# A change to a kernel

A Trainium2 kernel in Tile. Each change is traced through the code before it is run; then its result is given, and at the end why.

## The kernel

This version passes the check below. Parts that the changes do not touch are left out, as marked.

~~~python
import collections
import itertools
import math
from contextlib import ExitStack
import concourse.bass as bass
import concourse.tile as tile
from concourse import mybir
from concourse.bass import ds
from concourse.masks import make_identity
from concourse._compat import with_exitstack
F32 = mybir.dt.float32
BF16 = mybir.dt.bfloat16
F32R = mybir.dt.float32r
F16 = mybir.dt.float16
I32 = mybir.dt.int32
I16 = mybir.dt.int16
AF = mybir.ActivationFunctionType
OP = mybir.AluOpType
AX = mybir.AxisListType
DVE = mybir.EngineType.DVE
SP = mybir.EngineType.SP
ACT = mybir.EngineType.Activation
P = 128
FAR = 16383
LN_EPS = 1e-5
TOP_K = 2
CAPACITY_FACTOR = 1.25
PE = mybir.EngineType.PE
POOL = mybir.EngineType.Pool
# ... lines 30 to 48 left out
):
    nc = tc.nc
    N, D = x.shape
    (E,) = src.shape
    NE, _, FF = w1.shape
    NT = -(-N // P)
    ND = D // P
    NF = FF // P
    NCH = -(-E // P)
    NSB = -(-NCH // P)
    NPAD = NT * P
    NC = -(-NPAD // (2 * P))
    NPR = NC * P
    PK = 2 * NT
    TB = 7
    WP = 5
    WE = 512
# ... lines 66 to 70 left out
    whole = [(0, WE)] * WP
    assert NT % TB == 0 and D == 2 * P and N % 2 == 0 and PK <= P and E >= WE and NC % WP == 0
    NB_T = NT // TB
    QT = 4
    GC = 36
    GE = GC * P
    NQ = 14
    NGT = (NT - 4) * QT // (NQ + QT)
    NDT = NT - NGT
    G0 = NDT - 1 - -(-NGT * NQ // QT)
    GM = -(-GC // NQ)
    assert E >= GE and NQ > QT and G0 >= 2
    const = ctx.enter_context(tc.tile_pool(name="const", bufs=1))
    big = ctx.enter_context(tc.tile_pool(name="big", bufs=1))
    main = ExitStack()
    wide = main.enter_context(tc.tile_pool(name="wide", bufs=1))
    ap = main.enter_context(tc.tile_pool(name="ap", bufs=1))
    slots = main.enter_context(tc.tile_pool(name="slots", bufs=1))
    op2 = main.enter_context(tc.tile_pool(name="oh", bufs=2))
    dram = ctx.enter_context(tc.tile_pool(name="dram", bufs=1, space=bass.MemoryType.DRAM))
    def rows_of(i):
        return min(P, N - i * P)
    def node_rows(i):
        r = rows_of(i)
        return [(0, i * P, r)] + ([(r, 0, P - r)] if r < P else [])
    def bcast_row(pool, v, name, eng):
        t = pool.tile([P, v.shape[0]], F32, name=name)
        eng.dma_start(out=t, in_=v.partition_broadcast(P))
        return t
    NW = NC // WP
    WA = 3
    WN = WP * P
    WT = 2 * WN // P
    HG = 16
    def unit():
        return op2.tile([P, HG * (P + PK) // 2], F32, name="unit")
    assert HG * (P + PK) // 2 >= WP * P * 2 <= TB * D and NB_T % 2 == 1 and WN % P == 0
    SLOT = [0, 1, 2, 3, 4, 6, 5]
    HK = NT // 2
    assert NT == 2 * HK + 1
    dinv = big.tile([P, NT], F32, name="dinv")
    rs = big.tile([P, NT], F32, name="rs")
    sc = big.tile([P, NT], F32, name="sc")
    bad_i = big.tile([P, 1], I32, name="bad_i")
    mean2 = big.tile([P, NT], F32, name="mean2")
    rstd2 = big.tile([P, NT], F32, name="rstd2")
    hs_d = dram.tile([NPAD, D], F32, name="hs_d")
    hl_d = dram.tile([NPAD, 2 * D], F32, name="hl_d")
    tot = big.tile([P, 4], F32, name="tot")
    g_src = big.tile([P, NGT, GC], I32, name="g_src")
    g_dst = big.tile([P, NGT, GC], I32, name="g_dst")
    g_neg = g_dst.bitcast(F32)
    g_first = big.tile([P, NGT], F32, name="g_first")
    g_before = big.tile([P, NGT], F32, name="g_before")
    g_part = big.tile([P, 1], F32, name="g_part")
    deg = big.tile([P, NT], F32, name="deg")
    g_at = big.tile([P, NGT], I32, name="g_at")
    x1_d = dram.tile([NPAD, D], F32, name="x1_d")
    hp2 = [None] * NB_T
    pk_d = dram.tile([NSB * P * P, 2], F32, name="pk_d")
    ident_r = const.tile([P, P], F32R, name="ident_r")
    ident = ident_r.bitcast(F32)
    ident_b = const.tile([P, P], BF16, name="ident_b")
    iota_f = const.tile([P, P], F32, name="iota_f")
    ones = const.tile([P, P], F32, name="ones")
    acc = const.tile([P, D], F32, name="acc")
    back = const.tile([P, NE], F32, name="back")
    iota2 = wide.tile([P, P, 2], BF16, name="iota2")
    keyT = wide.tile([P, NPR], BF16, name="keyT")
    loT = wide.tile([P, NPR], BF16, name="loT")
    early = ap.tile([P, NT * P], F32, name="early", tag="a1")
    room = [0]
    def in_early(words, dtype):
        room[0] += words
        return early[:, room[0] - words : room[0]].bitcast(dtype)
    hk = []
    def h_room(i):
        t = ap.tile([P, NT * P], F32, name="hk", tag=f"a{i}")
        hk.append((i * HK, HK, t[:, : HK * D].rearrange("p (t d) -> p t d", d=D)))
    h_room(0)
    hk2 = wide.tile([P, 1, D], F32, name="hk2")
    def h_at(n, m=1):
        i = min(n // HK, 2)
        return hk[i][2][:, n - i * HK : n - i * HK + m, :]
    order = ExitStack()
    order.enter_context(tc.manual_schedule(engines={PE, DVE, ACT, SP, POOL}))
    with ExitStack() as ph:
        ep = ph.enter_context(tc.tile_pool(name="ep", bufs=1))
        wp = ph.enter_context(tc.tile_pool(name="wp", bufs=1))
        xt_ = ph.enter_context(tc.tile_pool(name="xt_", bufs=2))
        ps_t = ph.enter_context(tc.tile_pool(name="ps_t", bufs=2, space=bass.MemoryType.PSUM))
        ps_h = ph.enter_context(tc.tile_pool(name="ps_h", bufs=2, space=bass.MemoryType.PSUM))
        ps_k = ph.enter_context(tc.tile_pool(name="ps_k", bufs=1, space=bass.MemoryType.PSUM))
        ps_c = ph.enter_context(tc.tile_pool(name="ps_c", bufs=1, space=bass.MemoryType.PSUM))
# ... lines 165 to 167 left out
        edges = slots.tile([P, 2, NSB, P], I32, name="edges", tag="s1")
# ... lines 169 to 188 left out
        def x_room(i):
            if i % 2 == 0:
                x_two[0] = slots.tile([P, 2, TB, D], F32, name="xb", tag=f"s{2 + i // 2}")
            xbs[i] = x_two[0][:, i % 2]
            if i == NB_T - 1:
                xbs[NB_T] = x_two[0][:, 1].rearrange("p t d -> p (t d)")
        def x_load(i, held=False):
            xb = xbs[i]
            if held:
# ... lines 198 to 207 left out
        w_sb = ep.tile([P, ND, D], F32, name="w_sb")
# ... lines 209 to 214 left out
        NG = NW * P
# ... lines 216 to 219 left out
        mean_m = ep.tile([P, P], F32, name="mean_m")
        nc.vector.memset(mean_m, 1.0 / D)
        ones_b = ep.tile([P, 1], BF16, name="ones_b")
        nc.vector.memset(ones_b, 1.0)
        ident_0 = ep.tile([P, P], F32, name="ident_0")
        make_identity(nc, ident_0)
        to_node = ep.tile([P, P // 2, 2], F32, name="to_node")
# ... lines 227 to 230 left out
        q_i = ep.tile([P, NC], I32, name="q_i")
# ... lines 232 to 240 left out
        gi = ep.tile([P, 2 * NGT + 1], I32, name="gi")
# ... lines 242 to 244 left out
        q_f = ep.tile([P, NC], F32, name="q_f")
        nc.vector.tensor_copy(q_f, q_i)
        q_a = ep.tile([P, NC], F32, name="q_a")
        nc.vector.tensor_scalar(q_a, q_f, -1.0, 0.5, op0=OP.mult, op1=OP.add)
        q_n = ep.tile([P, NC], F32, name="q_n")
# ... lines 250 to 258 left out
        base = ep.tile([P, NW, WP], F32, name="base")
# ... lines 260 to 264 left out
        none = ep.tile([P, NC], F32, name="none")
        nc.vector.tensor_scalar(none, q_f, float(N), float(WE), op0=OP.is_ge, op1=OP.mult)
# ... lines 267 to 269 left out
        pw = ps_h.tile([P, 2, D], F32, name="p")
# ... lines 271 to 275 left out
        pcnt = ps_c.tile([P, P], F32, name="pcnt")
        s_f = ep.tile([P, NSB], F32, name="s_f")
# ... lines 278 to 289 left out
        st_f = ep.tile([P, NW], F32, name="st_f")
        st_i = ep.tile([P, NW], I32, name="st_i")
        st_a = ep.tile([P, NW, WP], F32, name="st_a")
# ... lines 293 to 295 left out
        pk = slots.tile([P, NSB, P, 2], F32, name="pk", tag="s0")
# ... lines 297 to 316 left out
        NH = -(-NT // 2)
        def h_step(m, between):
            if m < NH:
                nt = min(2, NT - 2 * m)
                pt = ps_t.tile([P, 2, ND, P], F32, name="pt")
# ... lines 322 to 327 left out
                xT = xt_.tile([P, 2, ND, P], F32, name="xT")
# ... lines 329 to 331 left out
            if m > 0:
                nt, xT = turned.pop(m - 1)
                p = ps_h.tile([P, 2, D], F32, name="p")
# ... lines 335 to 342 left out
        def h_some(n, between=lambda: None):
            for m in itertools.islice(steps, n):
                h_step(m, between)
                n -= 1
            return n == 0
        st = ep.tile([P, NT, 6], F32, name="st")
        def x_stats(i):
            for t in range(TB):
                nc.vector.bn_stats(st[:, i * TB + t, :], xbs[i][:, t, :])
        r_f = ep.tile([P, NC], F32, name="r_f")
        r_i = ep.tile([P, NC], I32, name="r_i")
# ... lines 354 to 407 left out
        ev = slots.tile([P, NW, WT, 2, P // 2], BF16, name="ev", tag=f"s{NB_T - 1}")
        kts, pkts = {}, {}
        def keys(w):
            key = kts[w] = wp.tile([P, WP, P], BF16, name="key")
            s = slice(w * WP, (w + 1) * WP)
            nc.vector.tensor_tensor(
                key, runs[w][:, :, :, 0], q_n[:, s].unsqueeze(2).to_broadcast([P, WP, P]),
                OP.subtract,
            )
        def turn_keys(w):
            key = kts.pop(w)
            lo = runs[w].rearrange("p j e f -> p j (e f)").bitcast(BF16)
            lo = lo.rearrange("p j (e f) -> p j e f", f=4)
            pks = [ps_k.tile([P, WP, P], BF16, name=f"pk{i}") for i in range(2)]
            for j in range(WP):
                nc.tensor.transpose(pks[0][:, j, :], key[:, j, :], ident_b)
            for j in range(WP):
                nc.tensor.transpose(pks[1][:, j, :], lo[:, j, :, 3], ident_b)
            pkts[w] = pks
        def keep_keys(w):
            for v, pk_ in zip((keyT, loT), pkts.pop(w)):
                nc.scalar.copy(
                    v[:, w * WN : (w + 1) * WN].rearrange("s (p j) -> s p j", j=WP),
                    pk_.rearrange("s j p -> s p j"),
                )
        def key_hots(w):
            for k in range(2):
                nc.vector.tensor_scalar(
                    ev[:, w, :, k, :],
                    keyT[:, w * WN : (w + 1) * WN].rearrange("s (t q) -> s t q", q=P // 2),
                    float((k + 1) * NT), None, op0=OP.is_lt,
                )
# ... lines 440 to 442 left out
        dm = ep.tile([P, NT], F32, name="dm")
        va = ep.tile([P, NT], F32, name="va")
        def x_rstd(b0, b1):
            t = slice(b0 * TB, b1 * TB)
            nc.vector.tensor_tensor(dm[:, t], st[:, t, 1], st[:, t, 4], OP.subtract)
            nc.vector.tensor_tensor(va[:, t], st[:, t, 2], st[:, t, 5], OP.add)
            nc.vector.scalar_tensor_tensor(
                dm[:, t], dm[:, t], 0.25, dm[:, t], op0=OP.mult, op1=OP.mult
            )
            nc.vector.scalar_tensor_tensor(
                va[:, t], va[:, t], 1.0 / D, dm[:, t], op0=OP.mult, op1=OP.add
            )
            nc.vector.tensor_scalar(va[:, t], va[:, t], LN_EPS, None, op0=OP.add)
        def x_root(f0, f1):
            t = slice(f0 * TB, f1 * TB)
            nc.scalar.activation(rs[:, t], va[:, t], AF.Sqrt)
        both = ep.tile([P, NT], F32, name="both")
        pdeg, pnode = (pcnt[:, NW + k * NT : NW + (k + 1) * NT] for k in range(2))
        def degrees(w):
            t0, t1 = w * WT, min((w + 1) * WT, NT)
            for n in range(t0, t1):
                nc.tensor.matmul(
                    pdeg[:, n : n + 1], ev[:, w, n - t0].rearrange("s k q -> s (k q)"), ones_b,
                    start=True, stop=True, skip_group_check=True,
                )
        def of_window(w):
            return slice(w * WT, min((w + 1) * WT, NT))
        def keep_both(w):
            nc.scalar.copy(both[:, of_window(w)], pdeg[:, of_window(w)])
        def by_node(w):
            nc.tensor.matmul(
                pnode[:, of_window(w)], to_node.rearrange("p q j -> p (q j)"),
                both[:, of_window(w)], start=True, stop=True, skip_group_check=True,
            )
        def add_own(w):
            nc.vector.tensor_scalar(
                deg[:, of_window(w)], pnode[:, of_window(w)], 1.0, None, op0=OP.add
            )
        def root(w):
            nc.scalar.activation(dinv[:, of_window(w)], deg[:, of_window(w)], AF.Sqrt)
        def scales(w):
            t = of_window(w)
            nc.vector.tensor_tensor(sc[:, t], rs[:, t], dinv[:, t], OP.mult)
            nc.vector.reciprocal(sc[:, t], sc[:, t])
            nc.vector.reciprocal(dinv[:, t], dinv[:, t])
        left = [min(TB, NT - i * TB) for i in range(NB_T)]
        def part_of(n):
            i, t = divmod(n, TB)
            if hp2[i] is None:
                hp2[i] = slots.tile([P, TB, 2, D], F32R, name=f"hp{i}", tag=f"s{SLOT[i]}")
            return i, [hp2[i][:, t, k, :] for k in range(2)], h_at(n)[:, 0, :], sc[:, n : n + 1]
        def high(n):
            _, (hi, _), h, s = part_of(n)
            nc.scalar.activation(hi, h, AF.Copy, scale=s)
        def low(n):
            i, (hi, lo), h, s = part_of(n)
            nc.vector.scalar_tensor_tensor(
                lo, h, s, hi.bitcast(F32), op0=OP.mult, op1=OP.subtract
            )
            left[i] -= 1
            if left[i] == 0:
                nc.sync.dma_start(
                    out=hl_d[i * TB * P : (i + 1) * TB * P, :]
                    .rearrange("(t p) d -> p t d", p=P),
                    in_=hp2[i].rearrange("p t k d -> p t (k d)").bitcast(F32),
                )
        ns = iter(range(NT))
        def some_parts(k):
            for n in itertools.islice(ns, k):
                high(n)
                low(n)
        h_some(2)
        search(0)
        h_some(2)
        x_load(3, True)
        search(1)
        x_stats(0)
# ... lines 520 to 522 left out
        h_some(2)
        x_load(4, True)
        search(3)
        x_stats(2)
# ... lines 527 to 551 left out
        def run(todo):
            for f, *a in todo:
                f(*a)
        lows = []
        late_act[10].append((x_load, 5, True))
        late_act[13].append((x_load, 6, True))
        for m in steps:
            run(pe[m])
# ... lines 560 to 569 left out
    with main:
        b_bc = bcast_row(wide, gnn_b, "b_bc", nc.sync)
        a_bc = bcast_row(wide, prelu_a, "a_bc", nc.sync)
        br_bc = bcast_row(const, br, "br_bc", nc.sync)
        wr_sb = const.tile([P, ND, NE], F32, name="wr_sb")
        nc.sync.dma_start(out=wr_sb, in_=wr.rearrange("(k p) e -> p k e", p=P))
        np_ = main.enter_context(tc.tile_pool(name="np", bufs=3))
        sp_ = main.enter_context(tc.tile_pool(name="sp", bufs=2))
        gp = main.enter_context(tc.tile_pool(name="gp", bufs=6))
        og = main.enter_context(tc.tile_pool(name="og", bufs=2))
        ps_g = main.enter_context(tc.tile_pool(name="ps_g", bufs=1, space=bass.MemoryType.PSUM))
        ps_a = main.enter_context(tc.tile_pool(name="ps_a", bufs=4, space=bass.MemoryType.PSUM))
        ps_o = main.enter_context(tc.tile_pool(name="ps_o", bufs=3, space=bass.MemoryType.PSUM))
        BG = 4
        NBG = P // 2 // BG
        NHG = P // 2 // HG
        NBH = HG // BG
        tiles, pouts, xs, x1s = {}, {}, {}, {}
        def counts(n, b):
            if n >= NDT:
                return
            if b == 0:
                tiles[n] = ap.tile([P, NT, P], F32R, name="a_t", tag=f"a{n % 2}")
            pa = ps_a.tile([P, BG, 2, NT], F32, name="pa")
            for i in range(BG):
                w = n * (P // 2) + b * BG + i
                oh_lo, oh_key = ohs[w // HG]
                q, t = divmod(w % HG, 2)
                nc.tensor.matmul(
                    pa[:, i].rearrange("p j h -> p (j h)"), oh_lo[:, q, :, t],
                    oh_key[:, q, :, t], start=True, stop=True,
                )
            nc.scalar.copy(
# ... lines 603 to 605 left out
        def own(n):
            a = tiles[n][:, n, :]
            nc.vector.tensor_tensor(a, a.bitcast(F32), ident, OP.add)
        def sums(n, h0, h1):
            if h0 == 0:
                pouts[n] = ps_o.tile([P, 2, D], F32, name="po")
            for h in range(h0, h1):
                g = (n + 1 + h) % NT
                nc.tensor.matmul(
                    pouts[n].rearrange("p k d -> p (k d)"), tiles[n][:, g, :],
                    hp2[g // TB][:, g % TB].rearrange("p k d -> p (k d)"),
                    start=(h == 0), stop=(h == NT - 1),
                )
        def load(n, name="xs"):
            xs[n] = np_.tile([P, D], F32, name=name, bufs=3 if name == "xs" else 1)
            for p0, r0, r in node_rows(n):
                nc.sync.dma_start(out=xs[n][p0 : p0 + r, :], in_=x[r0 : r0 + r, :])
        def node(n):
            x1 = sp_.tile([P, D], F32, name="x1")
            x1s[n] = x1
            for k, add in ((0, b_bc), (1, x1)):
                nc.vector.scalar_tensor_tensor(
                    x1, pouts[n][:, k, :], dinv[:, n : n + 1], add, op0=OP.mult, op1=OP.add
                )
            low = sp_.tile([P, D], F32, name="low")
            nc.vector.scalar_tensor_tensor(low, x1, 0.0, a_bc, op0=OP.min, op1=OP.mult)
            nc.vector.scalar_tensor_tensor(x1, x1, 0.0, low, op0=OP.max, op1=OP.add)
            nc.vector.tensor_tensor(x1, x1, xs.pop(n), OP.add)
            nc.sync.dma_start(out=x1_d[n * P : (n + 1) * P, :], in_=x1)
        def stat(n):
            x1 = x1s.pop(n)
            st = np_.tile([P, 6], F32, name="st2")
            mv = np_.tile([P, 2], F32, name="mv2")
            nc.vector.bn_stats(st, x1)
            nc.vector.bn_aggr(mv, st)
            r = rows_of(n)
            nc.vector.tensor_copy(mean2[:r, n : n + 1], mv[:r, 0:1])
            rs = rstd2[:, n : n + 1]
            nc.vector.tensor_scalar(rs[:r], mv[:r, 1:2], LN_EPS, None, op0=OP.add)
            nc.scalar.activation(rs[:r], rs[:r], AF.Sqrt)
            nc.vector.reciprocal(rs[:r], rs[:r])
            nc.vector.scalar_tensor_tensor(
                acc[:r], x1[:r], rs[:r], acc[:r], op0=OP.mult, op1=OP.add
            )
        def g_edges(g):
            if g >= NGT:
                return
            for v, t in ((src, g_src), (dst, g_dst)):
                nc.gpsimd.indirect_dma_start(
                    out=t[:, g, :], out_offset=None, in_=v.rearrange("(e o) -> e o", o=1),
                    in_offset=bass.IndirectOffsetOnAxis(ap=g_at[:, g : g + 1], axis=0),
                )
        def g_less(g):
            if g >= NGT:
                return
            nc.vector.scalar_tensor_tensor(
                g_neg[:, g, :], g_dst[:, g, :], -1.0,
                g_first[:, g : g + 1].to_broadcast([P, GC]), op0=OP.mult, op1=OP.add,
            )
        def g_check():
            least = np_.tile([P, 1], F32, name="least", bufs=1)
            nc.vector.tensor_reduce(least, keyT, AX.X, OP.min)
            nc.vector.tensor_scalar(tot[:, 1:2], least, 0.0, None, op0=OP.is_lt)
            some = sp_.tile([P, D], F32, name="low").bitcast(BF16)[:, : NGT * GC]
# ... lines 670 to 674 left out
            nc.vector.tensor_reduce(tot[:, 2:3], some, AX.X, OP.add)
            nc.vector.tensor_tensor(tot[:, 2:3], tot[:, 3:4], tot[:, 2:3], OP.subtract)
            pt = ps_o.tile([P, 2, D], F32, name="po")[:, 0, :3]
            nc.tensor.matmul(pt, ones, tot[:, :3], start=True, stop=True)
            bad_f = np_.tile([P, 3], F32, name="bad_f", bufs=1)
            nc.vector.tensor_scalar(
# ... lines 681 to 691 left out
        def fetch(n):
            for j in itertools.islice(g_put, n):
                if j < NGT * GC:
                    g_rows[j] = gp.tile([P, 2 * D], F32R, name="rows")
                    nc.gpsimd.indirect_dma_start(
                        out=g_rows[j], out_offset=None, in_=hl_d,
                        in_offset=bass.IndirectOffsetOnAxis(
                            ap=g_src[:, j // GC, j % GC : j % GC + 1], axis=0
                        ),
                    )
        def g_chunks(q):
            g, r = divmod(q, NQ)
            return g, range(r * GC // NQ, (r + 1) * GC // NQ) if 0 <= g < NGT else ()
        def g_hot(q):
            g, chunks = g_chunks(q)
            if not chunks:
                return
            oh = g_hots[q] = og.tile([P, GM, P], F32R, name="oh_g")
            for i, c in enumerate(chunks):
                nc.scalar.activation(oh[:, i, :], iota_f, AF.Abs, bias=g_neg[:, g, c : c + 1])
            oh = oh[:, : len(chunks), :]
            nc.scalar.activation(oh, oh.bitcast(F32), AF.Relu, scale=-1.0, bias=1.0)
        def g_sums(q):
            g, chunks = g_chunks(q)
            if not chunks:
                return
            n = NDT + g
            if chunks[0] == 0:
                pouts[n] = ps_g.tile([P, 2, D], F32, name="pg")
                nc.tensor.matmul(
                    pouts[n].rearrange("p k d -> p (k d)"), ident_r,
                    hp2[n // TB][:, n % TB].rearrange("p k d -> p (k d)"),
                    start=True, stop=False,
                )
            oh = g_hots.pop(q)
            for i, c in enumerate(chunks):
                nc.tensor.matmul(
                    pouts[n].rearrange("p k d -> p (k d)"), oh[:, i, :],
                    g_rows.pop(g * GC + c), start=False, stop=(c == GC - 1),
                )
            fetch(len(chunks))
        for n in range(3):
            load(n)
        def counts_of(n, c):
            for b in range(NBH):
                counts(n, c * NBH + b)
# ... lines 738 to 745 left out
        pto = ps_o.tile([P, 2, D], F32, name="po")
        nc.tensor.matmul(pto[:NT, 0, :P], deg, ones, start=True, stop=True)
        tto = sp_.tile([P, D], F32, name="low")[:, :P]
        nc.scalar.copy(tto[:NT], pto[:NT, 0, :P])
# ... lines 750 to 760 left out
        sums(0, summed, NT - 8)
        nc.tensor.matmul(pto[:, 1, :NGT], tto[:NT], g_before[:NT], start=True, stop=True)
        g_s = sp_.tile([P, D], F32, name="x1")[:, :NGT]
        nc.vector.tensor_tensor(g_s, pto[:, 1, :NGT], g_first, OP.subtract)
        nc.vector.tensor_scalar(g_s, g_s, 0.0, float(E - GE), op0=OP.max, op1=OP.min)
        nc.vector.tensor_scalar(g_at, g_s, g_part, None, op0=OP.add)
# ... lines 767 to 779 left out
        for n in range(1, NDT):
            for c in range(NHG):
# ... lines 782 to 788 left out
                done += NDT - 1
                if since == 0 and NDT <= done < NT:
                    node(done)
                if c == 1 and n > 0:
                    node(n - 1)
                    if n + 2 < NDT:
                        load(n + 2)
                if c == 2:
                    own(n)
                if since == 2 and NDT <= done < NT:
                    stat(done)
                if since == NQ - QT and NDT - 1 <= done < NT - 1:
                    load(done + 1, "xg")
                if c == 3 and n > 0:
                    stat(n - 1)
                g_sums(q)
                if since == 1 and q > 0:
                    g_edges(q // NQ + 3)
                if since == 9 and q > 0:
                    g_less(q // NQ + 3)
            if n == max(G0 - 2, 1):
# ... lines 810 to 817 left out
        if since < 2:
            stat(done)
        stat(NDT - 1)
        order.close()
    TN = 4
    AH = 3
    rest = NT % TN or TN
    groups = [(0, rest)] + [(t0, TN) for t0 in range(rest, NT, TN)]
    late = ctx.enter_context(tc.tile_pool(name="late", bufs=1))
    hp = ctx.enter_context(tc.tile_pool(name="hp", bufs=2))
    xp = ctx.enter_context(tc.tile_pool(name="xp", bufs=AH + 4))
    w1_sb = late.tile([P, TOP_K, ND, FF], F32, name="w1_sb")
    w2_sb = late.tile([P, TOP_K, NF, D], F32, name="w2_sb")
    b1_sb = late.tile([P, TOP_K, NF], F32, name="b1_sb")
    b2_sb = late.tile([P, D], F32, name="b2_sb")
    b2_t = late.tile([P, TOP_K, D], F32, name="b2_t")
    topw = late.tile([P, TOP_K], F32, name="topw")
    topi_i = late.tile([P, TOP_K], I32, name="topi_i")
    b1_r = late.tile([NE * NF, P], F32, name="b1_r")
    b1T = late.tile([P, NE * NF], F32, name="b1T")
    ahead = {}
    def take(i):
        yt = xp.tile([P, TN, D], F32, name="yt")
        xt = xp.tile([P, TN, D], F32, name="xt")
        xT = hp.tile([P, ND, TN * P], F32, name="xT2", bufs=AH + 2)
        ahead[i] = yt, xT, xt
        fill(i)
    def fill(i):
        t0, nt = groups[i]
        nc.sync.dma_start(
            out=ahead[i][2][:, :nt, :],
            in_=x1_d[t0 * P : (t0 + nt) * P, :].rearrange("(t p) d -> p t d", p=P),
        )
    def turn(i, ps_x, eng):
        t0, nt = groups[i]
        yt, xT, xt = ahead[i]
        px = ps_x.tile([P, ND, TN, P], F32, name="px")
        for t in range(nt):
            n = t0 + t
            eng.tensor_scalar(
                yt[:, t, :], xt[:, t, :], mean2[:, n : n + 1], rstd2[:, n : n + 1],
                op0=OP.subtract, op1=OP.mult,
            )
            for k in range(ND):
                nc.tensor.transpose(px[:, k, t, :], yt[:, t, k * P : (k + 1) * P], ident)
        for k in range(ND):
            nc.scalar.copy(xT[:, k, : nt * P], px[:, k, :nt, :].rearrange("p t e -> p (t e)"))
    def biases(i):
        _, nt = groups[i]
        yt, _, xt = ahead[i]
        nc.gpsimd.tensor_tensor(
            yt[:, :nt, :], yt[:, :nt, :], b2_sb.unsqueeze(1).to_broadcast([P, nt, D]), OP.add
        )
        nc.gpsimd.tensor_tensor(
            xt[:, :nt, :], xt[:, :nt, :], beta_bc.unsqueeze(1).to_broadcast([P, nt, D]), OP.add
        )
    with ExitStack() as ph:
        ph.enter_context(tc.manual_schedule(engines={PE, DVE, ACT, SP, POOL}))
        ps_x = ph.enter_context(tc.tile_pool(name="ps_x", bufs=2, space=bass.MemoryType.PSUM))
        nc.scalar.dma_start(out=b1_r, in_=b1.rearrange("e (f p) -> (e f) p", p=P))
        gamma_bc = bcast_row(late, gamma, "gamma_bc", nc.scalar)
        beta_bc = bcast_row(late, beta, "beta_bc", nc.scalar)
        for i in range(AH):
            take(i)
        def route(rp, ps_r, beside, turns):
            junk = rp.tile([P, NT], F32, name="junk")
            mrs = rp.tile([P, 1], F32, name="mrs")
# ... lines 885 to 887 left out
            acc_c = rp.tile([P, D], F32, name="acc_c")
            nc.vector.tensor_scalar(acc_c, acc, mrs, None, op0=OP.subtract)
            pm = ps_r.tile([P, ND], F32, name="pm")
            for k in range(ND):
                nc.tensor.matmul(
                    pm[:, k : k + 1], acc_c[:, k * P : (k + 1) * P], ones[:, 0:1],
                    start=True, stop=True,
                )
            mean_b = rp.tile([P, ND, P], F32, name="mean_b")
            nc.vector.tensor_copy(mean_b, pm.unsqueeze(2).to_broadcast([P, ND, P]))
            plog = ps_r.tile([P, NE], F32, name="plog")
            for k in range(ND):
                nc.tensor.matmul(
                    plog, mean_b[:, k, :], wr_sb[:, k, :], start=(k == 0), stop=(k == ND - 1)
                )
            beside()
            def col(name):
                return rp.tile([P, 1], F32, name=name)
            def row(name):
                return rp.tile([P, NE], F32, name=name)
            neg, ex, rw, m1, s1 = row("neg"), row("ex"), row("rw"), col("m1"), col("s1")
            nc.vector.scalar_tensor_tensor(
                neg, plog, -1.0 / N, br_bc, op0=OP.mult, op1=OP.subtract
            )
            nc.vector.tensor_reduce(m1, neg, AX.X, OP.min)
            nc.scalar.activation(ex, neg, AF.Exp, bias=m1, scale=-1.0, accum_out=s1)
            capacity = float(math.ceil(N * CAPACITY_FACTOR / NE))
            nc.vector.reciprocal(s1, s1)
            nc.vector.tensor_scalar(rw, ex, s1, capacity / N, op0=OP.mult, op1=OP.min)
            m2, m2n, s2 = col("m2"), col("m2n"), col("s2")
            nc.vector.tensor_reduce(m2, rw, AX.X, OP.max)
            nc.vector.tensor_scalar(m2n, m2, -1.0, None, op0=OP.mult)
            nc.scalar.activation(ex, rw, AF.Exp, bias=m2n, accum_out=s2)
            nc.vector.reciprocal(s2, s2)
            nc.vector.tensor_scalar(rw, ex, s2, None, op0=OP.mult)
            turns()
            pick = row("pick")
            first = [col("i0"), col("i1")]
            for k in range(TOP_K):
                nc.vector.tensor_reduce(topw[:, k : k + 1], rw, AX.X, OP.max)
                nc.vector.scalar_tensor_tensor(
# ... lines 929 to 934 left out
                )
                if k + 1 < TOP_K:
                    nc.vector.tensor_scalar(
                        pick, back, first[k], -2.0, op0=OP.is_equal, op1=OP.mult
                    )
                    nc.vector.tensor_tensor(rw, rw, pick, OP.add)
        def weights(col):
            for k, eng, et in ((0, nc.sync, SP), (1, nc.scalar, ACT)):
                e = nc.values_load(
                    topi_i[0:1, k : k + 1], engines=[et], min_val=0, max_val=NE - 1
# ... lines 945 to 948 left out
                eng.dma_start(
                    out=w2_sb[:, k], in_=w2[ds(e, 1)].rearrange("o (c p) f -> p (o c) f", p=P)
                )
                eng.dma_start(
                    out=b2_t[:, k], in_=b2[ds(e, 1)].rearrange("o d -> (o d)").partition_broadcast(P)
                )
            for k in range(TOP_K):
                e = nc.values_load(
                    topi_i[0:1, k : k + 1], engines=[DVE], min_val=0, max_val=NE - 1
                )
                nc.vector.tensor_copy(b1_sb[:, k], b1T[:, ds(e * NF, NF)])
            wn, s3 = col("wn"), col("s3")
            nc.vector.tensor_scalar(wn, topw[:, 0:1], -1.0, None, op0=OP.mult)
            nc.scalar.activation(topw, topw, AF.Exp, bias=wn, accum_out=s3)
            nc.vector.reciprocal(s3, s3)
            nc.vector.tensor_scalar(topw, topw, s3, None, op0=OP.mult)
        def otherwise():
            with tc.For_i(0, bad), ExitStack() as ph:
                fp = ph.enter_context(tc.tile_pool(name="fp", bufs=1))
                ps_f = ph.enter_context(tc.tile_pool(name="ps_f", bufs=1, space=bass.MemoryType.PSUM))
                NCF = E // P
                left = E - NCF * P
                NTF = N // P
                deg_f = fp.tile([P, NT], F32, name="deg_f")
                nc.vector.memset(deg_f, 1.0)
                wf = fp.tile([P, ND, D], F32, name="wf")
                nc.sync.dma_start(out=wf, in_=gnn_w.rearrange("(k p) n -> p k n", p=P))
                bf = bcast_row(fp, gnn_b, "bf", nc.sync)
                af = bcast_row(fp, prelu_a, "af", nc.sync)
                total = fp.tile([P, NT, D], F32, name="total")
                def of_chunk(v, c, pad, name):
                    t = fp.tile([P, 1], I32, name=name)
                    if c is None:
                        nc.vector.memset(t, pad)
                        nc.sync.dma_start(
                            out=t[:left, :], in_=v[NCF * P : E].rearrange("(p o) -> p o", o=1)
                        )
                    else:
                        nc.sync.dma_start(
                            out=t,
                            in_=v[: NCF * P].rearrange("(c p) -> p c", p=P)[:, ds(c, 1)],
                        )
                    return t
                def degrees(c):
                    d_i = of_chunk(dst, c, FAR, "d_i")
                    h_i = fp.tile([P, 1], I32, name="h_i")
                    nc.vector.tensor_scalar(h_i, d_i, 7, None, op0=OP.arith_shift_right)
                    l_i = fp.tile([P, 1], I32, name="l_i")
                    nc.vector.tensor_scalar(l_i, d_i, P - 1, None, op0=OP.bitwise_and)
                    hl_f = fp.tile([P, 2], F32, name="hl_f")
                    nc.vector.tensor_copy(hl_f[:, 0:1], h_i)
                    nc.vector.tensor_copy(hl_f[:, 1:2], l_i)
                    oh_h = fp.tile([P, NT], F32, name="oh_h")
                    nc.vector.tensor_scalar(oh_h, iota_f[:, :NT], hl_f[:, 0:1], None, op0=OP.is_equal)
                    oh_l = fp.tile([P, P], F32, name="oh_l")
                    nc.vector.tensor_scalar(oh_l, iota_f, hl_f[:, 1:2], None, op0=OP.is_equal)
                    pd = ps_f.tile([P, D], F32, name="pg")[:, :NT]
                    nc.tensor.matmul(pd, oh_l, oh_h, start=True, stop=True)
                    nc.vector.tensor_tensor(deg_f, deg_f, pd, OP.add)
                def tile_of(v, t):
                    if t is None:
                        return v[NTF * P : min(N, v.shape[0]), :]
                    return (
                        v[: NTF * P, :].rearrange("(t p) d -> p t d", p=P)[:, ds(t, 1), :]
                        .rearrange("p o d -> p (o d)")
                    )
                def col(v, t):
                    return v[:, NTF:] if t is None else v[:, ds(t, 1)]
                def layernorm_of(v, mean, rstd):
                    st = fp.tile([P, 6], F32, name="st_o")
                    mv = fp.tile([P, 2], F32, name="mv_o")
                    nc.vector.bn_stats(st, v)
                    nc.vector.bn_aggr(mv, st)
                    nc.vector.tensor_copy(mean, mv[:, 0:1])
                    nc.vector.tensor_scalar(rstd, mv[:, 1:2], LN_EPS, None, op0=OP.add)
                    nc.scalar.activation(rstd, rstd, AF.Sqrt)
                    nc.vector.reciprocal(rstd, rstd)
                def x_of(t):
                    xo = fp.tile([P, D], F32, name="xo")
                    if t is None:
                        nc.vector.memset(xo, 0.0)
                        nc.sync.dma_start(out=xo[: N - NTF * P, :], in_=tile_of(x, t))
                    else:
                        nc.sync.dma_start(out=xo, in_=tile_of(x, t))
                    return xo
                def scaled_h(t):
                    xo = x_of(t)
                    mo = fp.tile([P, 1], F32, name="mo")
                    ro = fp.tile([P, 1], F32, name="ro")
                    layernorm_of(xo, mo, ro)
                    nc.vector.tensor_scalar(xo, xo, mo, ro, op0=OP.subtract, op1=OP.mult)
                    pt = ps_f.tile([P, ND, P], F32, name="pt_o")
                    for k in range(ND):
                        nc.tensor.transpose(pt[:, k, :], xo[:, k * P : (k + 1) * P], ident)
                    xT = fp.tile([P, ND, P], F32, name="xT_o")
                    nc.vector.tensor_copy(xT, pt)
                    ph_ = ps_f.tile([P, D], F32, name="pg")
                    for k in range(ND):
                        nc.tensor.matmul(
                            ph_, xT[:, k, :], wf[:, k, :], start=(k == 0), stop=(k == ND - 1)
                        )
                    ho = fp.tile([P, D], F32, name="ho")
# ... lines 1051 to 1055 left out
                    if t is None:
                        nc.sync.dma_start(out=hs_d[NTF * P :, :], in_=ho)
                    else:
                        nc.sync.dma_start(out=tile_of(hs_d, t), in_=ho)
                def messages(c):
                    s_i2 = of_chunk(src, c, 0, "s_i2")
                    d_i2 = of_chunk(dst, c, FAR, "d_i2")
                    g_f = fp.tile([P, D], F32, name="g_f")
# ... lines 1064 to 1067 left out
                    d_f = fp.tile([P, 1], F32, name="d_f")
                    nc.vector.tensor_copy(d_f, d_i2)
                    with tc.For_i(0, NT) as t:
                        oh_d = fp.tile([P, P], F32, name="oh_d")
                        nc.vector.tensor_scalar(oh_d, iota_f, d_f, None, op0=OP.is_equal)
                        nc.vector.tensor_scalar(d_f, d_f, float(P), None, op0=OP.subtract)
                        pg = ps_f.tile([P, D], F32, name="pg")
                        nc.tensor.matmul(pg, oh_d, g_f, start=True, stop=True)
                        at = total[:, ds(t, 1), :].rearrange("p o d -> p (o d)")
                        nc.vector.tensor_tensor(at, at, pg, OP.add)
                def first_out(t):
# ... lines 1079 to 1082 left out
                    vo = fp.tile([P, D], F32, name="vo")
# ... lines 1084 to 1086 left out
                    lo = fp.tile([P, D], F32, name="lo_o")
# ... lines 1088 to 1090 left out
                    mo = fp.tile([P, 1], F32, name="mo2")
                    ro = fp.tile([P, 1], F32, name="ro2")
                    layernorm_of(vo, mo, ro)
                    r = P if t is not None else N - NTF * P
                    nc.vector.tensor_copy(col(mean2, t)[:r], mo[:r])
                    nc.vector.tensor_copy(col(rstd2, t)[:r], ro[:r])
# ... lines 1097 to 1099 left out
                    if t is None:
                        nc.sync.dma_start(out=x1_d[NTF * P :, :], in_=vo)
                    else:
                        nc.sync.dma_start(out=tile_of(x1_d, t), in_=vo)
                def over(n, some, rest_):
                    with tc.For_i(0, n) as i:
                        some(i)
                    if rest_:
                        some(None)
                over(NCF, degrees, left)
                nc.scalar.activation(deg_f, deg_f, AF.Sqrt)
                nc.vector.reciprocal(dinv, deg_f)
                over(NTF, scaled_h, NTF < NT)
                over(NCF, messages, left)
# ... lines 1114 to 1120 left out
        with ExitStack() as once:
            rp = once.enter_context(tc.tile_pool(name="rp", bufs=1))
            ps_r = once.enter_context(
                tc.tile_pool(name="ps_r", bufs=1, space=bass.MemoryType.PSUM)
            )
            dry = rp.tile([P, 1], F32, name="dry")
            nc.scalar.activation(dry, rstd2[:, NDT - 1 : NDT], AF.Exp, scale=0.0)
            def beside():
                pb1 = ps_r.tile([P, NE * NF], F32, name="pb1")
                nc.tensor.transpose(pb1, b1_r, ident[: NE * NF, : NE * NF])
                nc.scalar.copy(b1T, pb1)
            def turns():
                for i in range(AH - 1):
                    turn(i, ps_x, nc.gpsimd)
            route(rp, ps_r, beside, turns)
        otherwise()
        with ExitStack() as once:
            wp = once.enter_context(tc.tile_pool(name="wp", bufs=1))
            weights(lambda name: wp.tile([P, 1], F32, name=name))
            turn(AH - 1, ps_x, nc.gpsimd)
        for k in range(TOP_K):
            wk = topw[:, k : k + 1]
            if k == 0:
                nc.vector.tensor_scalar(b2_sb, b2_t[:, k], wk, None, op0=OP.mult)
            else:
                nc.vector.scalar_tensor_tensor(
                    b2_sb, b2_t[:, k], wk, b2_sb, op0=OP.mult, op1=OP.add
                )
        for k in range(TOP_K):
            nc.vector.tensor_scalar(
                w2_sb[:, k], w2_sb[:, k], topw[:, k : k + 1], None, op0=OP.mult
            )
        for i in range(AH):
            biases(i)
    with ExitStack() as ph:
        ph.enter_context(tc.manual_schedule(engines={PE, DVE, ACT, SP, POOL}))
        op_ = ph.enter_context(tc.tile_pool(name="op", bufs=3))
        ps_x = ph.enter_context(tc.tile_pool(name="ps_y", bufs=1, space=bass.MemoryType.PSUM))
        ps_1 = ph.enter_context(tc.tile_pool(name="ps_1", bufs=3, space=bass.MemoryType.PSUM))
        ps_2 = ph.enter_context(tc.tile_pool(name="ps_2", bufs=3, space=bass.MemoryType.PSUM))
        hTs = {}
        def layer_1(i):
            t0, nt = groups[i]
            cols = min(nt * P, N - t0 * P)
            xT = ahead[i][1]
            hT = hTs[i] = hp.tile([P, TOP_K, NF, TN * P], F32, name="hT")
            for e in range(TOP_K):
                for f in range(NF):
                    p1 = ps_1.tile([P, TN * P], F32, name="p1")
                    for k in range(ND):
                        nc.tensor.matmul(
                            p1[:, :cols], w1_sb[:, e, k, f * P : (f + 1) * P],
                            xT[:, k, :cols], start=(k == 0), stop=(k == ND - 1),
                        )
                    nc.scalar.activation(
                        hT[:, e, f, :cols], p1[:, :cols], AF.Gelu, bias=b1_sb[:, e, f : f + 1]
                    )
        def layer_2(i):
            t0, nt = groups[i]
            yt, _, xt = ahead.pop(i)
            hT = hTs.pop(i)
            st = op_.tile([P, TN, 6], F32, name="st3")
            mv = op_.tile([P, TN, 2], F32, name="mv3")
            rs = op_.tile([P, TN], F32, name="rs3")
            for t in range(nt):
                n = t0 + t
                r = rows_of(n)
                p2 = ps_2.tile([P, D], F32, name="p2")
                for e in range(TOP_K):
                    for f in range(NF):
                        nc.tensor.matmul(
                            p2[:r], hT[:, e, f, t * P : t * P + r], w2_sb[:, e, f, :],
                            start=(e == 0 and f == 0), stop=(e == TOP_K - 1 and f == NF - 1),
                        )
                y = yt[:r, t, :]
                nc.vector.tensor_tensor(y, y, p2[:r], OP.add)
                nc.vector.bn_stats(st[:r, t, :], y)
                nc.vector.bn_aggr(mv[:r, t, :], st[:r, t, :])
                rt = rs[:r, t : t + 1]
                nc.vector.tensor_scalar(rt, mv[:r, t, 1:2], LN_EPS, None, op0=OP.add)
                nc.scalar.activation(rt, rt, AF.Sqrt)
                nc.vector.scalar_tensor_tensor(
                    y, y, mv[:r, t, 0:1], gamma_bc[:r], op0=OP.subtract, op1=OP.mult
                )
                nc.vector.reciprocal(rt, rt)
                nc.vector.scalar_tensor_tensor(
                    y, y, rt, xt[:r, t, :], op0=OP.mult, op1=OP.add
                )
                nc.sync.dma_start(out=out[n * P : n * P + r, :], in_=y)
        take(AH)
        layer_1(0)
        for i in range(len(groups)):
            if i + 1 < len(groups):
                layer_1(i + 1)
            if i + AH < len(groups):
                turn(i + AH, ps_x, nc.vector)
                biases(i + AH)
            if i + AH + 1 < len(groups):
                take(i + AH + 1)
            layer_2(i)
_INS = [
    "x", "src", "dst", "L0_gnn_W", "L0_gnn_b", "L0_gnn_prelu_a", "L0_ffn_Wr", "L0_ffn_br",
    "L0_ffn_W1", "L0_ffn_b1", "L0_ffn_W2", "L0_ffn_b2", "L0_ffn_gamma", "L0_ffn_beta",
]
def kernel(**inputs):
    import numpy as _np
    import concourse.bacc as _bacc
    import concourse.tile as _tile
    from concourse import mybir as _mybir
    from concourse.bass_utils import run_bass_kernel_spmd as _run
    nc = _bacc.Bacc("TRN2", target_bir_lowering=False, num_devices=1)
    arrays, args = {}, []
    for name in _INS:
        a = _np.ascontiguousarray(inputs[name])
        arrays[f"in_{name}_dram"] = a
        args.append(
            nc.dram_tensor(
# ... lines 1238 to 1241 left out
    args.append(
        nc.dram_tensor("out_0_dram", x.shape, _mybir.dt.from_np(x.dtype), kind="ExternalOutput").ap()
# ... lines 1244 to 1246 left out
    r = _run(nc, [arrays], core_ids=[0])
    return r.results[0]["out_0_dram"]
~~~

## The check

Each version is built for the chip and then run in the instruction-level simulator with its race detector on. The run must end, and the outputs must be finite and agree with the reference within bounds. A version can fail by a data race, a semaphore race, a deadlock, NaN or inf, wrong values, a read of memory that it has not written, or a refusal by the build. The simulator fills memory that was never written with NaN and refuses most reads of bytes that still belong to an earlier tile. Tile gives a tile its slot at its first write; tiles of one tag take their slots in the order in which the code first writes them, while other ready work may be reordered; a deadlock over slots is found when the kernel is built.

## Change 1, to the kernel above

~~~diff
--- before.py
+++ after.py
@@ -833,6 +833,7 @@
     b2_t = late.tile([P, TOP_K, D], F32, name="b2_t")
     topw = late.tile([P, TOP_K], F32, name="topw")
     topi_i = late.tile([P, TOP_K], I32, name="topi_i")
+    HF, HD, HT = NF // 2, D // 2, TN // 2
     b1_r = late.tile([NE * NF, P], F32, name="b1_r")
     b1T = late.tile([P, NE * NF], F32, name="b1T")
     ahead = {}
@@ -1158,6 +1159,15 @@
         ps_x = ph.enter_context(tc.tile_pool(name="ps_y", bufs=1, space=bass.MemoryType.PSUM))
         ps_1 = ph.enter_context(tc.tile_pool(name="ps_1", bufs=3, space=bass.MemoryType.PSUM))
         ps_2 = ph.enter_context(tc.tile_pool(name="ps_2", bufs=3, space=bass.MemoryType.PSUM))
+        cp = ph.enter_context(tc.tile_pool(name="cp", bufs=1))
+        w2_t = cp.tile([P, 4, TOP_K, HF, HD], F32, name="w2_t")
+        h_s = cp.tile([P, 4, TOP_K, HF, HT * P], F32, name="h_s")
+        b11, b12 = w2_sb[:, :, :HF, :HD], w2_sb[:, :, :HF, HD:]
+        b21, b22 = w2_sb[:, :, HF:, :HD], w2_sb[:, :, HF:, HD:]
+        for k, p, q in (
+            (0, b12, b11), (1, b22, w2_t[:, 0]), (2, b22, b12), (3, b21, w2_t[:, 1]),
+        ):
+            nc.vector.tensor_tensor(w2_t[:, k], p, q, OP.subtract)
         hTs = {}
         def layer_1(i):
             t0, nt = groups[i]
@@ -1175,6 +1185,35 @@
                     nc.scalar.activation(
                         hT[:, e, f, :cols], p1[:, :cols], AF.Gelu, bias=b1_sb[:, e, f : f + 1]
                     )
+        def quarters(v):
+            c = HT * P
+            return v[:, :, :HF, :c], v[:, :, HF:, :c], v[:, :, :HF, c:], v[:, :, HF:, c:]
+        def combine(i):
+            if groups[i][1] < TN:
+                return
+            a11, a12, a21, a22 = quarters(hTs[i])
+            for k, p, q, op in (
+                (0, a21, a22, OP.add), (1, h_s[:, 0], a11, OP.subtract),
+                (2, a11, a21, OP.subtract), (3, a12, h_s[:, 1], OP.subtract),
+            ):
+                nc.vector.tensor_tensor(h_s[:, k], p, q, op)
+        def norm(i, t, st, mv, rs, yt, xt):
+            n = groups[i][0] + t
+            r = rows_of(n)
+            y = yt[:r, t, :]
+            nc.vector.bn_stats(st[:r, t, :], y)
+            nc.vector.bn_aggr(mv[:r, t, :], st[:r, t, :])
+            rt = rs[:r, t : t + 1]
+            nc.vector.tensor_scalar(rt, mv[:r, t, 1:2], LN_EPS, None, op0=OP.add)
+            nc.scalar.activation(rt, rt, AF.Sqrt)
+            nc.vector.scalar_tensor_tensor(
+                y, y, mv[:r, t, 0:1], gamma_bc[:r], op0=OP.subtract, op1=OP.mult
+            )
+            nc.vector.reciprocal(rt, rt)
+            nc.vector.scalar_tensor_tensor(
+                y, y, rt, xt[:r, t, :], op0=OP.mult, op1=OP.add
+            )
+            nc.sync.dma_start(out=out[n * P : n * P + r, :], in_=y)
         def layer_2(i):
             t0, nt = groups[i]
             yt, _, xt = ahead.pop(i)
@@ -1182,36 +1221,62 @@
             st = op_.tile([P, TN, 6], F32, name="st3")
             mv = op_.tile([P, TN, 2], F32, name="mv3")
             rs = op_.tile([P, TN], F32, name="rs3")
-            for t in range(nt):
-                n = t0 + t
-                r = rows_of(n)
-                p2 = ps_2.tile([P, D], F32, name="p2")
-                for e in range(TOP_K):
-                    for f in range(NF):
-                        nc.tensor.matmul(
-                            p2[:r], hT[:, e, f, t * P : t * P + r], w2_sb[:, e, f, :],
-                            start=(e == 0 and f == 0), stop=(e == TOP_K - 1 and f == NF - 1),
-                        )
-                y = yt[:r, t, :]
-                nc.vector.tensor_tensor(y, y, p2[:r], OP.add)
-                nc.vector.bn_stats(st[:r, t, :], y)
-                nc.vector.bn_aggr(mv[:r, t, :], st[:r, t, :])
-                rt = rs[:r, t : t + 1]
-                nc.vector.tensor_scalar(rt, mv[:r, t, 1:2], LN_EPS, None, op0=OP.add)
-                nc.scalar.activation(rt, rt, AF.Sqrt)
-                nc.vector.scalar_tensor_tensor(
-                    y, y, mv[:r, t, 0:1], gamma_bc[:r], op0=OP.subtract, op1=OP.mult
-                )
-                nc.vector.reciprocal(rt, rt)
-                nc.vector.scalar_tensor_tensor(
-                    y, y, rt, xt[:r, t, :], op0=OP.mult, op1=OP.add
-                )
-                nc.sync.dma_start(out=out[n * P : n * P + r, :], in_=y)
+            of_norm = st, mv, rs, yt, xt
+            if nt < TN:
+                for t in range(nt):
+                    r = rows_of(t0 + t)
+                    p2 = ps_2.tile([P, D], F32, name="p2")
+                    for e in range(TOP_K):
+                        for f in range(NF):
+                            nc.tensor.matmul(
+                                p2[:r], hT[:, e, f, t * P : t * P + r], w2_sb[:, e, f, :],
+                                start=(e == 0 and f == 0),
+                                stop=(e == TOP_K - 1 and f == NF - 1),
+                            )
+                    y = yt[:r, t, :]
+                    nc.vector.tensor_tensor(y, y, p2[:r], OP.add)
+                    norm(i, t, *of_norm)
+                return
+            a11, a12, a21, a22 = quarters(hT)
+            y11, y12 = yt[:, :HT, :HD], yt[:, :HT, HD:]
+            y21, y22 = yt[:, HT:, :HD], yt[:, HT:, HD:]
+            pX, pY, pZ = (ps_2.tile([P, HT, HD], F32, name="p2") for _ in range(3))
+            def product(p, a, b, start):
+                for t in range(HT):
+                    for e in range(TOP_K):
+                        for f in range(HF):
+                            nc.tensor.matmul(
+                                p[:, t], a[:, e, f, t * P : (t + 1) * P], b[:, e, f, :],
+                                start=start and e == 0 and f == 0,
+                                stop=(e == TOP_K - 1 and f == HF - 1),
+                                skip_group_check=True,
+                            )
+            def add(y, p):
+                nc.vector.tensor_tensor(y, y, p, OP.add)
+            product(pX, a11, b11, True)
+            product(pY, h_s[:, 0], w2_t[:, 0], True)
+            add(y11, pX)
+            product(pX, h_s[:, 1], w2_t[:, 1], False)
+            add(y22, pY)
+            product(pZ, a12, b21, True)
+            add(y12, pX)
+            product(pX, h_s[:, 2], w2_t[:, 2], False)
+            add(y11, pZ)
+            product(pY, h_s[:, 3], b22, False)
+            add(y22, pX)
+            product(pX, a22, w2_t[:, 3], False)
+            add(y12, pY)
+            for t in range(HT):
+                norm(i, t, *of_norm)
+            add(y21, pX)
+            for t in range(HT, TN):
+                norm(i, t, *of_norm)
         take(AH)
         layer_1(0)
         for i in range(len(groups)):
             if i + 1 < len(groups):
                 layer_1(i + 1)
+            combine(i)
             if i + AH < len(groups):
                 turn(i + AH, ps_x, nc.vector)
                 biases(i + AH)
~~~

### Trace

1. The diff, in order.
 - `HF, HD, HT = NF // 2, D // 2, TN // 2`: with D = 256 and TN = 4, HD = 128 and HT = 2.
 - Pool `cp`, bufs=1: `w2_t` holds four differences of quarters of `w2_sb`; `h_s` holds four combinations of quarters of `hT`.
 - Four DVE subtractions fill `w2_t`.
 - `quarters` and `combine(i)` read the whole of `hTs[i]` for groups of four tiles and write `h_s`.
 - `norm` holds the old normalisation and store, with `rows_of(n)` kept.
 - `layer_2`: the old loop remains for nt < TN. Full groups use `pX, pY, pZ` of tag `p2`, seven products, and DVE adds into `yt`.
 - The main loop calls `combine(i)` after `layer_1(i + 1)`.

2. Sizes. The asserts need NT % 7 == 0, NB_T odd, PK = 2·NT ≤ 128 and NC % 5 == 0. NT = 7, 21, 35, 49, 63 give NC = 4, 11, 18, 25, 32, so NT = 49 and NB_T = 7, which agrees with the seven entries of `SLOT`. N is even and lies from 6146 to 6272. `rest` = 49 % 4 = 1, so the groups are (0,1), (1,4), ..., (45,4), thirteen in all.

3. Is the algebra right? `quarters` gives A11, A12, A21, A22 with rows as tokens and columns as hidden features. `h_s` gets S1 = A21+A22, S2 = S1−A11, S3 = A11−A21, S4 = A12−S2. `w2_t` gets T1 = B12−B11, T2 = B22−T1, T3 = B22−B12 and B21−T2. Then y11 gets A11·B11 + A12·B21. y22 gets S1·T1 plus pX after three products. y12 gets pX after two products plus pY after S1·T1 + S4·B22. y21 gets pX after the fourth product, with the sign folded in. This is the Winograd form and is correct, provided PSUM accumulates as intended.

4. Operands of the first DVE instructions. `w2_t[:, 0]` is written at k = 0 and read at k = 1; `w2_t[:, 1]` is written at k = 1 and read at k = 3. `w2_sb` was scaled by `topw` in the previous block. All operands cover 128 partitions from partition 0 and have equal shapes [P, 2, HF, 128], so no quadrant mismatch arises.

5. PSUM space. `px` takes 2·4·128·4 = 4096 bytes, two banks at bufs=1; `p1` takes three banks; `p2` takes three. That makes eight. pX, pY and pZ are the three slots of one tag, first written in order X, Y, Z. The next group's three tiles wait for the adds that read `pX`, `pY` and `pZ` last, whose inputs are all issued earlier. No cycle appears there.

6. Does accumulation survive between products? Each of pX and pY is [P, 2, 128] fp32, 1024 bytes in one bank. In `product(pX, a11, b11, True)` the loop runs t = 0 with start at e = 0, f = 0, filling columns 0–127 and setting their bits. At t = 1, start is true again at e = 0, f = 0. By the Trainium skill's PSUM page, a first-matmul flag clears the written bits of the whole 2 KiB bank over the written quadrants, not only its own columns. The bits of columns 0–127 are now clear, their data intact, so `add(y11, pX)` still reads A11·B11 correctly.

7. The next visit is `product(pX, h_s[:, 1], w2_t[:, 1], False)`. Its first matmul at t = 0 has no start and finds clear bits, so it overwrites A11·B11. At t = 1 the bits are set and it adds. pY behaves the same: S1·T1 at t = 0 is replaced by S4·B22. `skip_group_check=True` silences a check and alters no bits. Hence y12, y22 and y21 lose terms in the first tile of each half. This is a finite, wrong value in every full group, seen only at the final comparison.

8. Which bytes of `hT` are written? `layer_1` has `cols = min(nt * P, N - t0 * P)`, and the activation writes only `hT[:, e, f, :cols]`. For group 1, t0 = 1: cols = 512. For group 6, t0 = 21: 512. For group 12, t0 = 45: N − 5760, from 386 to 512.

9. Which are read? The removed loop read `hT[:, e, f, t * P : t * P + r]`, with r = `rows_of(n)`; for n = 48 that ended exactly at cols. The new `combine(12)` runs because nt = 4, and reads `a21, a22` over columns 256–511 whole. `product(pX, a22, ...)` takes all of columns 384–511 too. If N is not a multiple of 128, columns cols..511 have no writer under this tile. As an example, N = 6250 gives cols = 490 and leaves 22 columns per (e, f).

10. Could an earlier tile supply them? `hT` comes from `hp` with bufs=2, so group 12 takes the slot of group 10. The bytes hold group 10's values but belong to that earlier tile, and a read of them is refused. Clipping survives only in `norm`, after the reads.

11. Is N ragged? The shape itself is not printed. The code has `node_rows` wrapping `(r, 0, P - r)`, `x_of(None)` loading `N - NTF * P` rows over a memset, and the clip in `layer_1`. The admissible range has one multiple of 128, namely 6272. Raggedness is therefore very likely, though not proved.

12. Order of `h_s` and `hT`. `combine(i)` rewrites `h_s` after the products of group i−1, which stand earlier on PE, and Tile adds the wait. ACT runs the Gelu of i+1 before the square roots of group i; those Gelus wait only for PE work issued earlier. `ahead.pop` and `hTs.pop` both follow `combine`. No hang is found.

13. SBUF space. `cp` adds 4·2·HF·128·4 + 4·2·HF·256·4 = 12288·HF bytes per partition. FF is not printed, so a total cannot be formed. With NF = 4 it adds 24 KiB; a larger FF could bring a refusal.

14. Omitted parts of `h_step`, `weights`, `first_out`, `g_check` and others are not touched by the diff, and the verdict does not rest on them.

15. Weighing. Two faults stand. The cleared bits in step 7 give wrong sums on every schedule but show only when outputs are compared. The read of unwritten columns in group 12 stops the simulated run before any comparison, given a ragged N. The forecast is the refused read at `combine(12)`; wrong values come next if N happens to be 6272.

Verdict before the run: it reads memory that it has not written, or goes out of bounds (chance of passing: 4 in 100).

### Result

The version read memory that it had not written, or went out of bounds.

~~~text
RuntimeError: Attempt to read data for sbuf tensor hT_13150 (id: 1237) accessed memory that's potentially conflicting with
  - hT_12857 (line 1176, id: 1229)
~~~

## Trying a fix

Steps 9 and 10 found it: the read tensor `hT_13150` and the stale `hT_12857` are two tiles of tag `hT` sharing a slot. `combine` needs a writer for `cols`..511; zeros keep the seven products. Step 7's `start` is mended too, so each bank's bits are cleared once.

~~~diff
--- before.py
+++ after.py
@@ -1175,4 +1175,6 @@
             xT = ahead[i][1]
             hT = hTs[i] = hp.tile([P, TOP_K, NF, TN * P], F32, name="hT")
+            if cols < nt * P:
+                nc.vector.memset(hT[:, :, :, cols : nt * P], 0.0)
             for e in range(TOP_K):
                 for f in range(NF):
@@ -1248,5 +1250,5 @@
                             nc.tensor.matmul(
                                 p[:, t], a[:, e, f, t * P : (t + 1) * P], b[:, e, f, :],
-                                start=start and e == 0 and f == 0,
+                                start=start and t == 0 and e == 0 and f == 0,
                                 stop=(e == TOP_K - 1 and f == HF - 1),
                                 skip_group_check=True,
~~~

The memset writes exactly the columns that the Gelu leaves out, so every quarter has a writer and padding tokens add zero. Its slot waits only for uses of group 10, all issued earlier. With one `start` per bank, the second half finds clear bits and overwrites, and later products add to both halves. Remaining risks are a bound on rounding in the seven-product form, and a group rule met by a first matmul without `start`. Both look small. Chance of passing: 86 in 100.

The patched version passed the check.

The run confirms that the two edits together pass; the patched version was not run on a chip. The `memset` cures the read: every column that `combine` and the products take now has a writer. The seven products stay for all full groups, at the cost of one more DVE write in the ragged one. The hunk on `start` was not run alone, so its need rests on the rule of step 7.

## Why change 1 failed

The rule comes from the stated check: a tile in a reused slot holds no data of its own until it is written, so every column that a DVE operation or a matmul product reads needs a writer under that tile. Before the change the slice ended at `t * P + r`, with `r = rows_of(n)`, which for the last tile is exactly `cols`.

By the code, a chip would probably not be harmed by this read (not run). The leftovers are finite Gelu outputs. They do enter first-half rows through `h_s`, but cancel algebraically in `y12` up to rounding, and rows past N are never stored.

The trace in hindsight. The forecast was right. Steps 8 to 10 decided it.

Step 10's "Clipping survives only in `norm`, after the reads" holds for the full-group path of `layer_2`, which group 12 takes, but not for the whole code: the nt < TN branch also keeps `r = rows_of(t0 + t)` and slices `hT` by it before its matmul, and `layer_1` keeps `cols`.

Step 12 says that the Gelus of group i+1 "wait only for PE work issued earlier". That is too narrow: their `hT` takes the slot of group i−1, whose tile `combine(i - 1)` also reads on DVE, so the slot's release depends on that DVE work too. It is issued earlier as well, so the finding of no hang stands.

The result settles step 11's doubt: N is ragged. FF and the space sum of step 13 stay unprinted, but the build got through.

Step 7's second fault follows from the Trainium skill's PSUM page, but the failing run stopped without showing it. The patched version does not have it: `start and t == 0 and e == 0 and f == 0` clears the bank once per tile, so t = 1 overwrites on clear bits and the later products add.

To carry over. When a loop clipped per tile is replaced by operations on a whole group, compare the columns that the producer writes for the last, ragged group with the columns the new operations read.
